# A change to a kernel

A Trainium2 kernel in Tile for eight cores. Each change is traced through the code before it is run; then its result is given, and at the end why.

## The inputs

From the reference program:

~~~python
kernel_name = 'mk_conv_attn_hybrid_d2_conv_nhwc128_90e233'
def setup_float32(seed: int = 0):
    np.random.seed(seed)
    _w = jnp.asarray
    def _rec_inputs():
        import jax
        import jax.numpy as jnp
        _gk = jax.random.key(0)
        x = -0.0005207 + 1.001 * jax.random.normal(jax.random.fold_in(_gk, 1), (4, 32, 128, 128), jnp.float32)
        return x
    x = _rec_inputs()
    def _L0_conv_setup():
        import jax, jax.numpy as jnp
        import numpy as np
        R = 2
        key = jax.random.key(0)
        k1, k2 = jax.random.split(key)
        x = jax.random.normal(k1, (4, 32, 128, 128), dtype=jnp.float32)
        gamma = jax.random.normal(k2, (1,), dtype=jnp.float32)
        return {'x': x, 'gamma': gamma}
    _L0_conv_all = _L0_conv_setup()
    _L0_conv_in = {k: v for k, v in _L0_conv_all.items() if k in ('gamma', )}
    del _L0_conv_all
    def _L1_attn_setup():
        import jax, jax.numpy as jnp
        import numpy as np
        B, N, D = (8, 8192, 128)
        H, KQ = (8, 64)
        key = jax.random.key(0)
        k1, k2, k3, k4 = jax.random.split(key, 4)
        std = 0.02
        x = jax.random.normal(k1, (B, N, D), dtype=jnp.float32)
        Wk = jax.random.normal(k2, (H, KQ, D), dtype=jnp.float32) * std
        Wq = jax.random.normal(k3, (H, KQ, D), dtype=jnp.float32) * std
        Wv = jax.random.normal(k4, (H, D, D), dtype=jnp.float32) * std
        return {'x': x, 'Wk': Wk, 'Wq': Wq, 'Wv': Wv}
    _L1_attn_all = _L1_attn_setup()
    _L1_attn_in = {k: v for k, v in _L1_attn_all.items() if k in ('Wk', 'Wq', 'Wv', )}
    del _L1_attn_all
    def _L1_ffn_setup():
        import jax, jax.numpy as jnp
        import numpy as np
        B, N, D, C, E, K = (8, 8192, 128, 128, 8, 2)
        key = jax.random.key(0)
        k0, k1, k2 = jax.random.split(key, 3)
        x = jax.random.normal(k0, (B, N, D), dtype=jnp.float32)
        router_w = jax.random.normal(k1, (D, E), dtype=jnp.float32) * 0.05
        router_b = jnp.zeros((E,), dtype=jnp.float32)
        expert_w = jax.random.normal(k2, (E, D, C), dtype=jnp.float32) * (1.0 / np.sqrt(D))
        expert_b = jnp.zeros((E, C), dtype=jnp.float32)
        return {'x': x, 'router_w': router_w, 'router_b': router_b, 'expert_w': expert_w, 'expert_b': expert_b}
    _L1_ffn_all = _L1_ffn_setup()
    _L1_ffn_in = {k: v for k, v in _L1_ffn_all.items() if k in ('router_w', 'router_b', 'expert_w', 'expert_b', )}
    del _L1_ffn_all
    return {
        "x": x,
        "L0_conv_gamma": _L0_conv_in["gamma"],
        "L1_attn_Wk": _L1_attn_in["Wk"],
        "L1_attn_Wq": _L1_attn_in["Wq"],
        "L1_attn_Wv": _L1_attn_in["Wv"],
        "L1_ffn_router_w": _L1_ffn_in["router_w"],
        "L1_ffn_router_b": _L1_ffn_in["router_b"],
        "L1_ffn_expert_w": _L1_ffn_in["expert_w"],
        "L1_ffn_expert_b": _L1_ffn_in["expert_b"],
    }
def setup_inputs():
    return {k: jnp.asarray(v).astype(jnp.bfloat16) for k, v in setup_float32(0).items()}
~~~

## The kernel

This version passes the check below. Parts that the changes do not touch are left out, as marked.

~~~python
from concourse import mybir, bass
from concourse.masks import make_identity
from concourse.replica_groups import get_cc_xor_peer_info
ACT = mybir.ActivationFunctionType
ALU = mybir.AluOpType
AX = mybir.AxisListType
ET = mybir.EngineType
f32 = mybir.dt.float32
bf16 = mybir.dt.bfloat16
N_ARMS = 512
CHUNKS = [(0, 4), (4, 3), (7, 3), (10, 2), (12, 2), (14, 2)]
def input_shard_spec():
    return {"x": (("core_a", "core_b"), None, "hbm", None)}
def peer(arm, xor):
    return get_cc_xor_peer_info(arm.logical, xor, node_id_4=arm.node_id_4)
def kernel(tc, ins, outs):
    nc = tc.nc
    out = outs[0]
    x = ins["x"]
    with (
        tc.manual_schedule(engines={ET.PE, ET.Activation, ET.DVE, ET.SP, ET.Pool}),
        tc.sbuf_pool(name="sb", bufs=1) as sb,
        tc.sbuf_pool(name="wk", bufs=4) as wk,
    ):
        T = sb.tile([128, 16, 128], bf16, name="T")
# ... lines 26 to 30 left out
        gam = sb.tile([128, 1], bf16, name="gam")
        wq = sb.tile([128, 4, 128], bf16, name="wq")
        wk_ = sb.tile([128, 4, 128], bf16, name="wk_")
        wv = sb.tile([128, 8, 128], bf16, name="wv")
        we = sb.tile([128, 8, 128], bf16, name="we")
        wr = sb.tile([128, 8], bf16, name="wr")
        rb = sb.tile([128, 8], bf16, name="rb")
        kb = sb.tile([32, 4, 128], bf16, name="kb")
        xres = sb.tile([128, 2, 8, 128], bf16, name="xres")
        ident = sb.tile([128, 128], bf16, name="ident")
        make_identity(nc, ident[:])
        nc.gpsimd.memset(kb[:], 0.0)
        qT = sb.tile([128, 16, 130], bf16, name="qT")
        qTp = sb.tile([128, 16, 130], bf16, name="qTp")
        qn = sb.tile([128, 16, 128], bf16, name="qn")
        qnp = sb.tile([128, 16, 128], bf16, name="qnp")
        nc.gpsimd.memset(qT[:, :, 128:130], 1.0)
        onesb = sb.tile([128, 1], bf16, name="onesb")
        nc.vector.memset(onesb[:], 1.0)
        mone = sb.tile([128, 1], f32, name="mone")
        nc.vector.memset(mone[:], -1.0)
        epsc = sb.tile([128, 1], f32, name="epsc")
        nc.vector.memset(epsc[:], 1e-5)
        cmat = sb.tile([128, 128], bf16, name="cmat")
        gamf = sb.tile([128, 1], f32, name="gamf")
        idg = sb.tile([128, 128], bf16, name="idg")
        rbf = sb.tile([128, 8], f32, name="rbf")
        def late_loads():
            nc.sync.dma_start(out=gam[:], in_=ins["L0_conv_gamma"][:].unsqueeze(0).broadcast_to([128, 1]))
            nc.sync.dma_start(out=wq[:], in_=ins["L1_attn_Wq"][:].rearrange("(j a) k d -> (a k) j d", a=2))
            nc.sync.dma_start(out=wk_[:], in_=ins["L1_attn_Wk"][:].rearrange("(j a) k d -> (a k) j d", a=2))
            nc.sync.dma_start(out=wv[:], in_=ins["L1_attn_Wv"][:].rearrange("h e d -> e h d"))
            nc.sync.dma_start(out=we[:], in_=ins["L1_ffn_expert_w"][:].rearrange("e d c -> d e c"))
            nc.sync.dma_start(out=wr[:], in_=ins["L1_ffn_router_w"][:, :])
            nc.sync.dma_start(out=rb[:], in_=ins["L1_ffn_router_b"][:].unsqueeze(0).broadcast_to([128, 8]))
            for k in range(4):
                nc.sync.dma_start(out=kb[k * 8:(k + 1) * 8, k, :], in_=ins["L1_ffn_expert_b"][:, :])
            xr = x[0].rearrange("c (e f h r) w -> e f r c h w", e=2, f=2, r=2)
            for e in range(2):
                for f in range(2):
                    for r in range(2):
                        p0 = f * 64 + r * 32
                        nc.sync.dma_start(out=xres[p0:p0 + 32, e], in_=xr[e, f, r])
        Mpeer = sb.tile([128, 128], bf16, name="Mpeer")
        every = sb.tile([128, 8, 16, 128], bf16, name="every")
        Mb = sb.tile([128, 128], bf16, name="Mb")
        T1p = sb.tile([128, 8, 4, 256], bf16, name="T1p")
        mine = sb.tile([128, 16, 128], bf16, name="mine")
        x1 = sb.tile([128, 2, 8, 128], bf16, name="x1")
        x1s = sb.tile([128, 2, 8, 128], bf16, name="x1s")
        x1sT = sb.tile([128, 2048], bf16, name="x1sT")
        idv = ident[:].rearrange("p (f r c) -> p f r c", f=2, r=2)
        def tokcols(t, e, h):
            return t.rearrange("p (h r e f c) -> p h e f r c", h=2, r=2, e=2, f=2, c=32)[:, h, e]
        with tc.collective(
            replica_groups=[list(range(8))],
            shared_outs=[qnp[:], qTp[:], Mpeer[:], T1p[:], every[:]],
            sems=5 + len(CHUNKS),
        ) as cc:
            st = sb.tile([128, 6, 16], f32, name="st")
            mv = sb.tile([128, 16], f32, name="mv")
            dm = sb.tile([128, 16], f32, name="dm")
            rstd = sb.tile([128, 16], f32, name="rstd")
            def gv(t, A, h):
                if A == 0:
                    return t.rearrange("p (e a g) -> p a e g", e=2, a=2)[:, 0]
                return t.rearrange("p (e a q h) -> p a h e q", e=2, a=2, q=2)[:, 1, h]
            def slots(A, h, xp):
                r = []
                for q in range(2):
                    for e in range(2):
                        for g in ((0, 1) if A == 0 else (h,)):
                            src = None
                            if xp is not None:
                                src = xp[q][:, e, g, :] if A == 0 else xp[h, q][:, e, :]
                            r.append((e, 4 * A + 2 * q + g, src))
                return r
            def ln_stats(A, h, xp):
                for e, s, src in slots(A, h, xp):
                    if src is None:
                        src = x1[:, e, s, :]
                    nc.vector.bn_stats(st[:, :, e * 8 + s], src)
            def ln_agg(A, h):
                mvv, dmv = gv(mv[:], A, h), gv(dm[:], A, h)
                nc.vector.tensor_tensor(dmv, gv(st[:, 1], A, h), gv(st[:, 4], A, h), ALU.subtract)
                nc.vector.tensor_tensor(mvv, gv(st[:, 2], A, h), gv(st[:, 5], A, h), ALU.add)
                nc.vector.tensor_tensor(dmv, dmv, dmv, ALU.mult)
                nc.vector.scalar_tensor_tensor(mvv, dmv, 32.0, mvv, ALU.mult, ALU.add)
            def ln_rstd(A, h):
                mvv = gv(mv[:], A, h)
                nc.scalar.activation(mvv, mvv, ACT.Ln, scale=1.0 / 128, bias=epsc[:])
                nc.scalar.activation(gv(rstd[:], A, h), mvv, ACT.Exp, scale=-0.5)
            def ln_apply(A, h, xp, n_act):
                sl = slots(A, h, xp)
                for i, (e, s, src) in enumerate(sl):
                    if src is None:
                        src = x1[:, e, s, :]
                    r = rstd[:, e * 8 + s:e * 8 + s + 1]
                    if i < len(sl) - n_act:
                        nc.vector.tensor_scalar(x1s[:, e, s, :], src, r, None, ALU.mult)
                    else:
                        nc.scalar.activation(x1s[:, e, s, :], src, ACT.Copy, scale=r)
            def xt_pe(A, tp, hs=(0, 1)):
                for h in hs:
                    for q in range(2):
                        for e in range(2):
                            nc.tensor.transpose(tokcols(tp[:, q * 512:(q + 1) * 512], e, h), x1s[:, e, 4 * A + 2 * q + h, :], ident[:])
# ... lines 138 to 141 left out
            ):
                pS_ctx = tc.psum_pool(name="pS", bufs=2)
                pS = pS_ctx.__enter__()
                def bank(name, dt=f32):
                    return pa.tile([128, 512 if dt == f32 else 1024], dt, name=name, tag="a")
                Tv = T[:].rearrange("p (q h r) (w s) -> p q r s h w", q=4, h=2, r=2, s=2)
                d2 = sb.tile([128, 16], f32, name="d2")
                ri = sb.tile([128, 16], f32, name="ri")
                qs = sa.tile([128, 16, 128], bf16, name="qs")
                tps, tns = {}, {}
                def pos_pe(q):
                    tp = bank(f"tp{q}", bf16)
                    for rr in range(4):
                        for h in range(2):
                            nc.tensor.transpose(tp[h * 64:(h + 1) * 64, rr * 128:(rr + 1) * 128],
                                                Tv[:, q, rr % 2, rr // 2, h], ident[:])
                    tps[q] = tp
                def pos_evac(q):
                    nc.vector.tensor_copy(qT[:, q * 4:q * 4 + 4, 0:128].rearrange("p b (r c) -> p b r c", r=4),
                                          tps[q][:, 0:512].rearrange("p (r b c) -> p b r c", r=4, b=4))
                def pos_sq(q, act):
                    for b in range(4):
                        t = q * 4 + b
                        jk = sp.tile([128, 128], bf16, name=f"jk{t}", tag="jk")
                        if b % 2 == 0 or not act:
                            nc.vector.tensor_tensor_reduce(out=jk[:], in0=qT[:, t, 0:128], in1=qT[:, t, 0:128], op0=ALU.mult,
                                                           op1=ALU.add, scale=1.0, scalar=0.0, accum_out=d2[:, t:t + 1])
                        else:
                            nc.scalar.activation(jk[:], qT[:, t, 0:128], ACT.Square, accum_out=d2[:, t:t + 1])
                def pos_ri(q):
                    g = slice(q * 4, q * 4 + 4)
                    nc.scalar.activation(ri[:, g], d2[:, g], ACT.Ln)
                    nc.scalar.activation(ri[:, g], ri[:, g], ACT.Exp, scale=-0.5)
                def pos_scale(q, act):
                    for b in range(4):
                        t = q * 4 + b
                        if b % 2 == 0 or not act:
                            nc.vector.tensor_scalar(qs[:, t, :], qT[:, t, 0:128], ri[:, t:t + 1], None, ALU.mult)
                        else:
                            nc.scalar.activation(qs[:, t, :], qT[:, t, 0:128], ACT.Copy, scale=ri[:, t:t + 1])
                def pos_tn(q):
                    tn = bank(f"tn{q}", bf16)
                    for b in range(4):
                        nc.tensor.transpose(tn[:, b * 128:(b + 1) * 128], qs[:, q * 4 + b, :], ident[:])
                    tns[q] = tn
                def pos_out(q, act=False):
                    dst = qn[:, q * 4:q * 4 + 4, :].rearrange("p a b -> p (a b)")
                    if act:
                        nc.scalar.copy(dst, tns[q][:, 0:512])
                    else:
                        nc.vector.tensor_copy(dst, tns[q][:, 0:512])
# ... lines 193 to 206 left out
                pos_evac(2)
                pos_evac(3)
                late_loads()
                own = list(range(16))
                halves = [[("o", t) for t in own] + [("p", t) for t in range(8, 16)] + [("p", t) for t in range(8)],
                          [("o", t) for t in range(8, 16)] + [("p", t) for t in range(8, 16)]]
                steps = [(A, k) for A in range(2) for k in halves[A]]
                Ss = {}
                qB = qn[:, 8:16, :].rearrange("p a (i x) -> p i a x", i=4)
                T1o = sa.tile([128, 8, 4, 256], bf16, name="T1o")
                T1x = sa.tile([128, 8, 4, 256], bf16, name="T1x")
                PBo = sa.tile([128, 8, 4, 256], bf16, name="PBo")
                PBp = sa.tile([128, 8, 4, 256], bf16, name="PBp")
                def score(i):
                    A, (src, t) = steps[i]
                    Sp = pS.tile([128, 1024], f32, name=f"S{i}", tag="S")
                    kt = qn[:, t, :] if src == "o" else qnp[:, t, :]
                    for j in range(2):
                        if A == 0:
                            rhs = qn[:, j * 4:j * 4 + 4, :].rearrange("p a b -> p (a b)")
                        else:
                            rhs = qB[:, 2 * j:2 * j + 2]
                        nc.tensor.matmul(Sp[:, j * 512:(j + 1) * 512], kt, rhs, start=True, stop=True)
                    Ss[i] = Sp
                def mirror(PT, src, a):
                    T1 = T1o if src == "o" else T1x
                    dst = T1[:].rearrange("p b j (a x) -> p a (b j) x", a=8)[:, a]
                    nc.vector.transpose(out=dst, in_=PT[:].rearrange("p (m y) -> p m y", y=32))
                def spread(T1, PB):
                    for i in range(4):
                        for j in range(4):
                            nc.sync.dma_start(out=PB[j * 32:(j + 1) * 32, :, i, :], in_=T1[i * 32:(i + 1) * 32, :, j, :])
                def exchange_p():
                    for arm in tc.SwitchCoreId([ET.Pool], n=N_ARMS):
                        p = peer(arm, 1)
                        cc.remote_dma(T1p[:], T1x[:], remote_sem=cc.sems[3], pid=p.peer_pid,
                                      routing_id=p.peer_routing_id, dma_engine_mask=p.peer_dma_mask)
                    cc.wait_inc(cc.sems[3], 16, acquire=[T1p[:]])
                    spread(T1p, PBp)
                def exchange():
                    for arm in tc.SwitchCoreId([ET.Pool], n=N_ARMS):
                        p = peer(arm, 1)
                        cc.remote_dma(qnp[:], qn[:], remote_sem=cc.sems[0], pid=p.peer_pid,
                                      routing_id=p.peer_routing_id, dma_engine_mask=p.peer_dma_mask)
                        cc.remote_dma(qTp[:], qT[:], remote_sem=cc.sems[1], pid=p.peer_pid,
                                      routing_id=p.peer_routing_id, dma_engine_mask=p.peer_dma_mask)
                    cc.wait_inc(cc.sems[0], 16, acquire=[qnp[:]])
                    cc.wait_inc(cc.sems[1], 16, acquire=[qTp[:]])
                Wd = {}
                def center(w, n):
                    s = sb.tile([128, n], f32, name=f"cs_{w.name}")
                    nc.vector.tensor_reduce(s[:], w[:], AX.X, ALU.add)
                    nc.vector.tensor_scalar(s[:], s[:], 1.0 / 128, None, ALU.mult)
                    o = sb.tile([128, n, 128], bf16, name=f"c_{w.name}")
                    nc.vector.tensor_tensor(o[:], w[:], s[:].unsqueeze(2).broadcast_to([128, n, 128]), ALU.subtract)
                    return o
                AT = sb.tile([128, 8, 128], bf16, name="AT")
                WvT = sb.tile([128, 1024], bf16, name="WvT")
                Wc = sb.tile([128, 1024], bf16, name="Wc")
                Rx = sb.tile([128, 9], bf16, name="Rx")
                def consts():
                    nc.vector.tensor_copy(gamf[:], gam[:])
                    nc.vector.tensor_copy(rbf[:], rb[:])
                    nc.vector.tensor_scalar(cmat[:], ident[:], -1.0 / 128, None, ALU.add)
                    nc.vector.tensor_scalar(idg[:], ident[:], gamf[:], None, ALU.mult)
                def w_center():
                    Wd["q"], Wd["k"], Wd["v"] = center(wq, 4), center(wk_, 4), center(wv, 8)
                def w_at(h2):
                    ps = bank(f"at{h2}")
                    for i in range(4):
                        pr = slice(64 * h2, 64 * h2 + 64)
                        nc.tensor.matmul(ps[:, i * 128:(i + 1) * 128], Wd["k"][pr, i, :], Wd["q"][pr, i, :], start=True, stop=True)
                    nc.vector.tensor_copy(AT[:, h2 * 4:h2 * 4 + 4, :].rearrange("p a b -> p (a b)"), ps[:])
                def w_vt():
                    ps = bank("wvt", bf16)
                    for h in range(8):
                        nc.tensor.transpose(ps[:, h * 128:(h + 1) * 128], Wd["v"][:, h, :], ident[:])
                    nc.vector.tensor_copy(WvT[:], ps[:])
                def w_c(j):
                    ps = bank(f"wc{j}")
                    nc.tensor.matmul(ps[:], cmat[:], we[:].rearrange("p e c -> p (e c)")[:, j * 512:(j + 1) * 512], start=True, stop=True)
                    nc.vector.tensor_copy(Wc[:, j * 512:(j + 1) * 512], ps[:])
                def w_r():
                    ps = bank("wr_")
                    nc.tensor.matmul(ps[:, 0:8], cmat[:], wr[:], start=True, stop=True)
                    nc.vector.tensor_copy(Rx[:, 0:8], ps[:, 0:8])
                    nc.vector.tensor_copy(Rx[:, 8:9], onesb[:])
                xqs = {}
                def post_scale(A, banks):
                    w = 3
                    if A not in xqs:
                        xqs[A] = (sb.tile([128, 8, 128], bf16, name=f"xq{A}"), sb.tile([128, 8], f32, name=f"rc{A}"))
                    xq, rc = xqs[A]
                    av = [a[:, 0:390].rearrange("p (a b) -> p a b", b=130) for a in accs[A]]
                    us = [(j, slice(w * j, min(w * j + w, 8)), min(w, 8 - w * j)) for j in banks]
                    for i in range(len(us) + 1):
                        if i < len(us):
                            j, u, n = us[i]
                            nc.vector.reciprocal(rc[:, u], av[j][:, 0:n, 128])
                        if i > 0:
                            j, u, n = us[i - 1]
                            nc.vector.tensor_tensor(xq[:, u, :], av[j][:, 0:n, 0:128],
                                                    rc[:, u].unsqueeze(2).broadcast_to([128, n, 128]), ALU.mult)
                def post_a(q):
                    t = bank(f"xpA{q}")
                    xp = t[:].rearrange("p (e h w) -> p e h w", e=2, h=2)
                    nc.tensor.matmul(xp, ident[:], xres[:, :, 2 * q:2 * q + 2, :], start=True, stop=False)
                    for hq in range(4):
                        f = hq % 2
                        for s_ in range(2):
                            o = xp[f * 64:f * 64 + 64, hq // 2].rearrange("p h (w s) -> p s (h w)", s=2)[:, s_]
                            nc.tensor.matmul(o, xqs[0][0][:, q * 4 + hq, s_ * 64:s_ * 64 + 64], idg[:],
                                             start=False, stop=(hq >= 2 and s_ == 1))
                    nc.vector.tensor_copy(x1[:, :, 2 * q:2 * q + 2, :], xp)
                def post_b_res(xp, h):
                    for q in range(2):
                        nc.tensor.matmul(xp[h, q], ident[:], xres[:, :, 4 + 2 * q + h, :], start=(h == 1 or q == 0), stop=False)
                def post_b(xp, i):
                    h, v = i // 2, i % 2
                    idx = idg[:].rearrange("p (e f x) -> p f e x", e=2, f=2)
                    for q in range(2):
                        for f in range(2):
                            for s_ in range(2):
                                o = xp[h, q][f * 64:f * 64 + 64].rearrange("p e (v x s) -> p v s e x", v=2, s=2)[:, v, s_]
                                nc.tensor.matmul(o, xqs[1][0][:, 2 * i + q, s_ * 64:s_ * 64 + 64], idx[:, f],
                                                 start=False, stop=(v == 1 and s_ == 1 and (q == 1 or h == 1)))
                fill = {
# ... lines 334 to 336 left out
                    3: [lambda: pos_tn(2), lambda: pos_out(2)],
                    4: [lambda: pos_tn(3), lambda: pos_out(3)],
                    5: [exchange],
                    18: [lambda: spread(T1o, PBo)],
                    24: [exchange_p, consts, w_center],
                    33: [lambda: w_c(0)], 34: [lambda: w_c(1)], 35: [w_r], 36: [lambda: w_at(0)], 37: [lambda: w_at(1)], 38: [w_vt],
                    40: [lambda: post_a(0)],
                    42: [lambda: post_a(1)],
                    43: [lambda: ln_stats(0, 0, None), lambda: ln_agg(0, 0)],
                    47: [lambda: ln_rstd(0, 0), lambda: ln_apply(0, 0, None, 0)],
                }
                accs = {}
                score(0)
                score(1)
                def av_mm(A, u, lhsT, V, first, last):
                    w = 3
                    nc.tensor.matmul(accs[A][u // w][:, (u % w) * 130:(u % w) * 130 + 129], lhsT, V,
                                     start=(first and u % w == 0), stop=(last and (u % w == w - 1 or u == 7)))
                def vals(src, t):
                    return qT[:, t, 0:129] if src == "o" else qTp[:, t, 0:129]
                for i, (A, (src, t)) in enumerate(steps):
                    first = i in (0, 32)
                    if first:
                        accs[A] = [bank(f"av{A}_{j}") for j in range(3)]
                    PT = sp.tile([128, 1024], bf16, name=f"PT{i}", tag="PT", bufs=6)
                    nc.scalar.activation(PT[:], Ss.pop(i)[:], ACT.Exp, bias=mone[:])
                    if A == 0 and t >= 8:
                        mirror(PT, src, t - 8)
                    for fn in fill.get(i, []):
                        fn()
                    if i + 2 < len(steps):
                        score(i + 2)
                    for u in range(8 if i < 47 else 0):
                        av_mm(A, u, PT[:, u * 128:(u + 1) * 128], vals(src, t), first, i == 31)
                    if i == 31:
                        post_scale(0, (0, 1, 2))
                def mirrored(us, srcs="op"):
                    for src in srcs:
                        PB = PBo if src == "o" else PBp
                        for t in range(8):
                            for u in us:
                                av_mm(1, u, PB[:, t, u // 2, (u % 2) * 128:(u % 2 + 1) * 128], vals(src, t), False, src == "p" and t == 7)
                pS_ctx.__exit__(None, None, None)
                with tc.psum_pool(name="pX", bufs=4) as pX:
                    def xbank(name):
                        return pX.tile([128, 512], f32, name=name, tag="x")
                    def v4(t):
                        return t[:].rearrange("p (e h w) -> p e h w", e=2, h=2)
# ... lines 385 to 388 left out
                    G = xbank("G")
                    def warm(n):
                        for _ in range(n):
                            nc.tensor.matmul(wt[:, 0:128], ident[:], ident[:], start=True, stop=True)
                    def gram(A, h):
                        sl = slots(A, h, None)
                        for n, (e, sg, _) in enumerate(sl):
                            t = x1s[:, e, sg, :]
                            nc.tensor.matmul(G[:, 0:128], t, t, start=(A == 0 and n == 0), stop=(A == 1 and h == 1 and n == 3))
                    def post_evac(h):
                        for q in range(2):
                            nc.scalar.copy(x1[:, :, 4 + 2 * q + h, :], xpB[h, q])
                    def t2_res(j, hs):
                        A, q = j // 2, j % 2
                        for h in hs:
                            for e in range(2):
                                nc.tensor.matmul(tokcols(tps[j][:], e, h), x1[:, e, 4 * A + 2 * q + h, :], idv,
                                                 start=(h == 0 and e == 0), stop=False)
                    def xt_evac(h):
                        nc.vector.tensor_copy(x1sT[:, 1024:2048].rearrange("p (q h t) -> p q h t", q=2, h=2)[:, :, h],
                                              xtB[:, 0:1024].rearrange("p (q h t) -> p q h t", q=2, h=2)[:, :, h])
                    xtA = bank("xtA", bf16)
                    mirrored((0, 1, 2), "o")
                    for u in range(8):
                        av_mm(1, u, PT[:, u * 128:(u + 1) * 128], vals(*steps[47][1]), False, False)
                    mirrored((0, 1, 2), "p")
                    post_scale(1, (0,))
                    xt_pe(0, xtA)
                    for q in range(2):
                        nc.vector.tensor_copy(x1sT[:, q * 512:(q + 1) * 512], xtA[:, q * 512:(q + 1) * 512])
                    mirrored((3, 4, 5))
                    post_b_res(xpB, 0)
                    post_b_res(xpB, 1)
                    post_b(xpB, 0)
                    post_scale(1, (1,))
                    gram(0, 0)
                    mirrored((6, 7), "o")
                    post_b(xpB, 1)
                    post_b(xpB, 2)
                    ln_stats(1, 0, xpB)
                    ln_agg(1, 0)
                    ln_rstd(1, 0)
                    ln_apply(1, 0, xpB, 4)
                    mirrored((6, 7), "p")
                    post_scale(1, (2,))
                    tps = {j: bank(f"t2p{j}") for j in range(2)}
                    t2_res(0, (0, 1))
                    post_b(xpB, 3)
# ... lines 437 to 450 left out
                    Gb = sb.tile([128, 128], bf16, name="Gb")
# ... lines 452 to 456 left out
                    t2_res(3, (0,))
                    post_evac(1)
                    if True:
                        T1f = T1o[:].rearrange("p b j x -> p (b j x)")
                        def small(name, dt=f32):
                            return pX.tile([128, 512 if dt == f32 else 1024], dt, name=name, tag="x")
                        def ybank(name):
                            return bank(name)
# ... lines 465 to 480 left out
                        for arm in tc.SwitchCoreId([ET.Pool], n=N_ARMS):
                            p = peer(arm, 1)
                            cc.remote_dma(Mpeer[:], Mb[:], remote_sem=cc.sems[2], pid=p.peer_pid,
                                          routing_id=p.peer_routing_id, dma_engine_mask=p.peer_dma_mask)
                        cc.wait_inc(cc.sems[2], 16, acquire=[Mpeer[:]])
                        t2T = T1f[:, 1024:3072].rearrange("p (a b) -> p a b", b=128)
                        sqT = T1f[:, 3072:5120].rearrange("p (a b) -> p a b", b=128)
# ... lines 488 to 492 left out
                        def t2_evac(j):
                            d = t2T[:, j * 4:j * 4 + 4, :].rearrange("p a b -> p (a b)")
                            if j % 2 == 0:
                                nc.vector.tensor_copy(d, tps[j][:])
                            else:
                                nc.scalar.copy(d, tps[j][:])
                        def t2_sq(j):
                            d = t2T[:, j * 4:j * 4 + 4, :].rearrange("p a b -> p (a b)")
                            dq = sqT[:, j * 4:j * 4 + 4, :].rearrange("p a b -> p (a b)")
                            if j % 2 == 0:
                                nc.vector.tensor_tensor(dq, d, d, ALU.mult)
                            else:
                                nc.scalar.activation(dq, tps[j][:], ACT.Square)
                        m2 = sb.tile([128, 16], f32, name="m2")
                        r2 = sb.tile([128, 16], f32, name="r2")
                        top = sb.tile([128, 16], f32, name="top")
                        rr2 = sb.tile([128, 16], f32, name="rr2")
                        lg = sb.tile([128, 16, 8], f32, name="lg")
                        ex = sb.tile([128, 16, 8], f32, name="ex")
                        l2 = sb.tile([128, 16, 8], f32, name="l2")
                        ww = sb.tile([128, 16, 8], f32, name="ww")
                        wb = sb.tile([128, 16, 8], bf16, name="wb")
                        def router_mm(H):
                            for k in range(8 * H, 8 * H + 8):
                                nc.tensor.matmul(RPs[H][:, k - 8 * H, 0:9], t2T[:, k, :], Rx[:], start=True, stop=True)
                            for k in range(8 * H, 8 * H + 8):
                                nc.tensor.matmul(RPs[H][:, k - 8 * H, 9:10], sqT[:, k, :], onesb[:], start=True, stop=True)
# ... lines 520 to 523 left out
                            def b8(t):
                                return t.unsqueeze(2).broadcast_to([128, 8, 8])
# ... lines 526 to 530 left out
                            def rs():
                                nc.scalar.activation(m, m, ACT.Ln, scale=1.0 / 128, bias=epsc[:])
                                nc.scalar.activation(r, m, ACT.Exp, scale=-0.5)
# ... lines 534 to 537 left out
                            def ex_():
                                tt(e, l, b8(tp_), ALU.subtract)
                                nc.scalar.activation(e, e, ACT.Exp)
# ... lines 541 to 549 left out
                        def router_b(H):
                            ks = slice(8 * H, 8 * H + 8)
                            nc.gpsimd.tensor_tensor(wb[:, ks], ex[:, ks], top[:, ks].unsqueeze(2).broadcast_to([128, 8, 8]), ALU.mult)
                        wT = sb.tile([32, 4, 128], bf16, name="wT")
                        def bias_prep(H):
                            wt_ps = small(f"wtp{H}", bf16)
                            for j in range(2):
                                k = 8 * H + 4 * j
                                nc.tensor.transpose(wt_ps[0:32, j * 128:(j + 1) * 128], wb[:, k:k + 4, :].rearrange("p a b -> p (a b)"), ident[:])
                            nc.scalar.copy(wT[:, 2 * H:2 * H + 2].rearrange("p a b -> p (a b)"), wt_ps[0:32, 0:256])
                        Ys, prs, ops = {}, {}, {}
                        chunk_of = {k: ci for ci, (k0, kn) in enumerate(CHUNKS) for k in range(k0, k0 + kn)}
                        def get_op(ci):
                            if ci not in ops:
                                ops[ci] = small(f"op{ci}")
                            return ops[ci]
                        def ymm(k):
                            Ys[k] = []
                            for j in range(2):
                                y = ybank(f"y{k}_{j}")
                                nc.tensor.matmul(y[:], t2T[:, k, :], Wc[:, j * 512:(j + 1) * 512], start=True, stop=True)
                                Ys[k].append(y)
                            ci = chunk_of[k]
                            j = k - CHUNKS[ci][0]
                            nc.tensor.matmul(get_op(ci)[:, j * 128:(j + 1) * 128], t2T[:, k, :], ident[:], start=(j == 0), stop=False)
                        NEV = 2
                        ysb = T1f[:, 5120:8192].rearrange("p (a b) -> p a b", b=1024)
                        def yevac(k, j):
                            nc.scalar.copy(ysb[:, k, j * 512:(j + 1) * 512], Ys[k][j][:])
                        def prod(k):
                            pr = wk.tile([128, 1024], bf16, name=f"pr{k}", tag="pr")
                            y0, y1 = Ys.pop(k)
                            prs[k] = pr
                            def io(e):
                                c = slice(e * 128, (e + 1) * 128)
                                if k < NEV:
                                    src = ysb[:, k, c]
                                else:
                                    src = (y0, y1)[e // 4][:, (e % 4) * 128:(e % 4 + 1) * 128]
                                return pr[:, c], src, ww[:, k, e:e + 1]
# ... lines 590 to 608 left out
                            nc.gpsimd.tensor_tensor(pr[:, 128:384], pr[:, 128:384], pr[:, 640:896], ALU.add)
                        def red(k, op, j, last):
                            o = op[:, j * 128:(j + 1) * 128]
                            es = list(range(8)) if k < NEV else [3, 0, 7, 1, 2]
                            for e in es:
                                nc.tensor.matmul(o, ident[:], prs[k][:, e * 128:(e + 1) * 128], start=False, stop=(last and e == es[-1]))
                        def bias(ci):
                            k0, kn = CHUNKS[ci]
                            k = k0
                            while k < k0 + kn:
                                n = min(k0 + kn, (k // 4 + 1) * 4) - k
                                nc.tensor.matmul(ops[ci][:, (k - k0) * 128:(k - k0 + n) * 128], wT[:, k // 4, :],
                                                 kb[:, k % 4:k % 4 + n, :].rearrange("p a b -> p (a b)"), start=False, stop=False)
                                k += n
                        def hot(n):
                            for _ in range(n):
                                nc.tensor.matmul(get_op(1)[:], ident[:], Wc[:, 0:512], start=True, stop=True)
# ... lines 626 to 683 left out
                        for ci, (k0, kn) in enumerate(CHUNKS):
# ... lines 685 to 704 left out
                            for arm in tc.SwitchCoreId([ET.Pool], n=N_ARMS):
                                r = arm.logical % 8
                                if r:
# ... lines 708 to 714 left out
                                    if ci == len(CHUNKS) - 1:
                                        cc.wait_inc(cc.sems[5 + ci], bin(p.peer_dma_mask).count("1") * len(CHUNKS),
                                                    acquire_for_writing=[mine[:]], block_collective=True)
                                else:
                                    cnt = 0
                                    for q in range(1, 8):
                                        cnt += bin(get_cc_xor_peer_info(arm.logical ^ q, q, node_id_4=arm.node_id_4).peer_dma_mask).count("1")
                                    cc.wait_inc(cc.sems[4 + ci], cnt, acquire=[every[:, :, k0:k0 + kn, :]])
                            stores(k0, kn)
~~~

## The check

Each version is built for the chip and then run in the instruction-level simulator with its race detector on. The run must end, and the outputs must be finite and agree with the reference within bounds. A version can fail by a data race, a semaphore race, a deadlock, NaN or inf, wrong values, a read of memory that it has not written, or a refusal by the build. The simulator fills memory that was never written with NaN and refuses most reads of bytes that still belong to an earlier tile. Tile gives a tile its slot at its first write; tiles of one tag take their slots in the order in which the code first writes them, while other ready work may be reordered; a deadlock over slots is found when the kernel is built.

## Change 1, to the kernel above

~~~diff
--- before.py
+++ after.py
@@ -74,7 +74,8 @@
         Mpeer = sb.tile([128, 128], bf16, name="Mpeer")
         every = sb.tile([128, 8, 16, 128], bf16, name="every")
         Mb = sb.tile([128, 128], bf16, name="Mb")
-        T1p = sb.tile([128, 8, 4, 256], bf16, name="T1p")
+        PBp = sb.tile([128, 2, 4, 4, 256], bf16, name="PBp")
+        PQp = [sb.tile([128, 4, 4, 128], bf16, name=f"PQp{A}") for A in range(2)]
         mine = sb.tile([128, 16, 128], bf16, name="mine")
         x1 = sb.tile([128, 2, 8, 128], bf16, name="x1")
         x1s = sb.tile([128, 2, 8, 128], bf16, name="x1s")
@@ -84,8 +85,8 @@
             return t.rearrange("p (h r e f c) -> p h e f r c", h=2, r=2, e=2, f=2, c=32)[:, h, e]
         with tc.collective(
             replica_groups=[list(range(8))],
-            shared_outs=[qnp[:], qTp[:], Mpeer[:], T1p[:], every[:]],
-            sems=5 + len(CHUNKS),
+            shared_outs=[qnp[:], qTp[:], Mpeer[:], PBp[:], PQp[0][:], PQp[1][:], every[:]],
+            sems=7 + len(CHUNKS),
         ) as cc:
             st = sb.tile([128, 6, 16], f32, name="st")
             mv = sb.tile([128, 16], f32, name="mv")
@@ -207,42 +208,67 @@
                 pos_evac(2)
                 pos_evac(3)
                 late_loads()
-                own = list(range(16))
-                halves = [[("o", t) for t in own] + [("p", t) for t in range(8, 16)] + [("p", t) for t in range(8)],
-                          [("o", t) for t in range(8, 16)] + [("p", t) for t in range(8, 16)]]
+                def full(src, t):
+                    return ((src, t, 0), (src, t, 1))
+                def pair(src, t):
+                    return ((src, t, 1), (src, t + 1, 1))
+                halves = [[full("o", t) for t in range(4)] + [pair("o", 4), pair("o", 6)] + [full("o", t) for t in range(8, 16)]
+                          + [full("p", t) for t in range(4)] + [full("p", t) for t in range(8, 16)] + [pair("p", 4), pair("p", 6)],
+                          [full("p", t) for t in range(8, 12)] + [full("o", t) for t in range(8, 12)]
+                          + [pair("p", 12), pair("p", 14), pair("o", 12), pair("o", 14)]]
                 steps = [(A, k) for A in range(2) for k in halves[A]]
+                NA, NS = len(halves[0]), len(steps)
                 Ss = {}
-                qB = qn[:, 8:16, :].rearrange("p a (i x) -> p i a x", i=4)
-                T1o = sa.tile([128, 8, 4, 256], bf16, name="T1o")
-                T1x = sa.tile([128, 8, 4, 256], bf16, name="T1x")
-                PBo = sa.tile([128, 8, 4, 256], bf16, name="PBo")
-                PBp = sa.tile([128, 8, 4, 256], bf16, name="PBp")
+                T1o = sa.tile([128, 2, 4, 4, 256], bf16, name="T1o")
+                T1x = sa.tile([128, 2, 4, 4, 256], bf16, name="T1x")
+                PBo = sa.tile([128, 2, 4, 4, 256], bf16, name="PBo")
+                TQo = sa.tile([128, 4, 4, 128], bf16, name="TQo")
+                TQx = qs[:].rearrange("p (j b) z -> p j b z", j=4)
+                PQo = sa.tile([128, 4, 4, 128], bf16, name="PQo")
                 def score(i):
-                    A, (src, t) = steps[i]
+                    A, halves_ = steps[i]
                     Sp = pS.tile([128, 1024], f32, name=f"S{i}", tag="S")
-                    kt = qn[:, t, :] if src == "o" else qnp[:, t, :]
-                    for j in range(2):
-                        if A == 0:
-                            rhs = qn[:, j * 4:j * 4 + 4, :].rearrange("p a b -> p (a b)")
-                        else:
-                            rhs = qB[:, 2 * j:2 * j + 2]
-                        nc.tensor.matmul(Sp[:, j * 512:(j + 1) * 512], kt, rhs, start=True, stop=True)
+                    for j, (src, t, v) in enumerate(halves_):
+                        kt = qn[:, t, :] if src == "o" else qnp[:, t, :]
+                        t0 = 8 * A + 4 * v
+                        nc.tensor.matmul(Sp[:, j * 512:(j + 1) * 512], kt, qn[:, t0:t0 + 4, :].rearrange("p a (i x) -> p i a x", i=4),
+                                         start=True, stop=True)
                     Ss[i] = Sp
                 def mirror(PT, src, a):
                     T1 = T1o if src == "o" else T1x
-                    dst = T1[:].rearrange("p b j (a x) -> p a (b j) x", a=8)[:, a]
+                    dst = T1[:].rearrange("p v j b (a x) -> p a (v j b) x", a=8)[:, a]
                     nc.vector.transpose(out=dst, in_=PT[:].rearrange("p (m y) -> p m y", y=32))
-                def spread(T1, PB):
+                def mirror_q(PT, src, a):
+                    T1 = TQo[:] if src == "o" else TQx
+                    dst = T1.rearrange("p j b (a x) -> p a (j b) x", a=4)[:, a]
+                    nc.vector.transpose(out=dst, in_=PT[:, 512:1024].rearrange("p (m y) -> p m y", y=32))
+                def spread():
                     for i in range(4):
                         for j in range(4):
-                            nc.sync.dma_start(out=PB[j * 32:(j + 1) * 32, :, i, :], in_=T1[i * 32:(i + 1) * 32, :, j, :])
-                def exchange_p():
+                            nc.sync.dma_start(out=PBo[j * 32:(j + 1) * 32, :, i].rearrange("p v b z -> p v (b z)"),
+                                              in_=T1o[i * 32:(i + 1) * 32, :, j].rearrange("p v b z -> p v (b z)"))
+                def spread_q():
+                    for i in range(4):
+                        for j in range(4):
+                            nc.sync.dma_start(out=PQo[j * 32:(j + 1) * 32, i].rearrange("p b z -> p (b z)"),
+                                              in_=TQo[i * 32:(i + 1) * 32, j].rearrange("p b z -> p (b z)"))
+                def send_spread(src, dst, sem, whole):
                     for arm in tc.SwitchCoreId([ET.Pool], n=N_ARMS):
                         p = peer(arm, 1)
-                        cc.remote_dma(T1p[:], T1x[:], remote_sem=cc.sems[3], pid=p.peer_pid,
-                                      routing_id=p.peer_routing_id, dma_engine_mask=p.peer_dma_mask)
-                    cc.wait_inc(cc.sems[3], 16, acquire=[T1p[:]])
-                    spread(T1p, PBp)
+                        pieces = []
+                        for i in range(4):
+                            for j in range(4):
+                                si, di = slice(i * 32, i * 32 + 32), slice(j * 32, j * 32 + 32)
+                                sap = src[si, :, j].rearrange("p v b z -> p v (b z)") if whole else src[si, j].rearrange("p b z -> p (b z)")
+                                dap = dst[di, :, i].rearrange("p v b z -> p v (b z)") if whole else dst[di, i].rearrange("p b z -> p (b z)")
+                                pieces.append(([sap], [bass.Dst(dap, rid=p.peer_routing_id, pnc=p.peer_pid, write_sem=sem.sem)]))
+                        cc.remote_dma_fused([bass.RemoteDMATransfer(dma_engine_mask=p.peer_dma_mask, pieces=pieces)])
+                        cnt = bin(get_cc_xor_peer_info(arm.logical ^ 1, 1, node_id_4=arm.node_id_4).peer_dma_mask).count("1")
+                        cc.wait_inc(sem, cnt, acquire=[dst])
+                def exchange_p():
+                    send_spread(T1x[:], PBp[:], cc.sems[3], True)
+                def exchange_q(A):
+                    send_spread(TQx, PQp[A][:], cc.sems[5 + len(CHUNKS) + A], False)
                 def exchange():
                     for arm in tc.SwitchCoreId([ET.Pool], n=N_ARMS):
                         p = peer(arm, 1)
@@ -311,12 +337,14 @@
                     t = bank(f"xpA{q}")
                     xp = t[:].rearrange("p (e h w) -> p e h w", e=2, h=2)
                     nc.tensor.matmul(xp, ident[:], xres[:, :, 2 * q:2 * q + 2, :], start=True, stop=False)
-                    for hq in range(4):
-                        f = hq % 2
-                        for s_ in range(2):
-                            o = xp[f * 64:f * 64 + 64, hq // 2].rearrange("p h (w s) -> p s (h w)", s=2)[:, s_]
-                            nc.tensor.matmul(o, xqs[0][0][:, q * 4 + hq, s_ * 64:s_ * 64 + 64], idg[:],
-                                             start=False, stop=(hq >= 2 and s_ == 1))
+                    idx = idg[:].rearrange("p (e f x) -> p f e x", e=2, f=2)
+                    for i in range(4):
+                        h, v = i // 2, i % 2
+                        for f in range(2):
+                            for s_ in range(2):
+                                o = xp[f * 64:f * 64 + 64, :, h].rearrange("p e (v x s) -> p v s e x", v=2, s=2)[:, v, s_]
+                                nc.tensor.matmul(o, xqs[0][0][:, 4 * q + i, s_ * 64:s_ * 64 + 64], idx[:, f],
+                                                 start=False, stop=(i == 3 and s_ == 1))
                     nc.vector.tensor_copy(x1[:, :, 2 * q:2 * q + 2, :], xp)
                 def post_b_res(xp, h):
                     for q in range(2):
@@ -337,45 +365,75 @@
                     3: [lambda: pos_tn(2), lambda: pos_out(2)],
                     4: [lambda: pos_tn(3), lambda: pos_out(3)],
                     5: [exchange],
-                    18: [lambda: spread(T1o, PBo)],
-                    24: [exchange_p, consts, w_center],
-                    33: [lambda: w_c(0)], 34: [lambda: w_c(1)], 35: [w_r], 36: [lambda: w_at(0)], 37: [lambda: w_at(1)], 38: [w_vt],
-                    40: [lambda: post_a(0)],
-                    42: [lambda: post_a(1)],
-                    43: [lambda: ln_stats(0, 0, None), lambda: ln_agg(0, 0)],
-                    47: [lambda: ln_rstd(0, 0), lambda: ln_apply(0, 0, None, 0)],
+                    6: [spread_q],
+                    15: [spread],
+                    18: [lambda: exchange_q(0)],
+                    20: [consts, w_center],
+                    26: [exchange_p],
+                    29: [lambda: w_c(0)], 30: [lambda: w_c(1), w_r], 31: [lambda: w_at(0)], 32: [lambda: w_at(1), lambda: exchange_q(1)], 33: [w_vt],
+                    34: [lambda: post_a(0)],
+                    36: [lambda: post_a(1), spread_q],
+                    37: [lambda: ln_stats(0, 0, None), lambda: ln_agg(0, 0)],
+                    39: [lambda: ln_rstd(0, 0), lambda: ln_apply(0, 0, None, 0)],
                 }
                 accs = {}
                 score(0)
                 score(1)
-                def av_mm(A, u, lhsT, V, first, last):
-                    w = 3
-                    nc.tensor.matmul(accs[A][u // w][:, (u % w) * 130:(u % w) * 130 + 129], lhsT, V,
-                                     start=(first and u % w == 0), stop=(last and (u % w == w - 1 or u == 7)))
+                av_n = {}
+                def av_mm(A, u, lhsT, V):
+                    j, w = u // 3, u % 3
+                    n = av_n[A, j] = av_n.get((A, j), 0) + 1
+                    nc.tensor.matmul(accs[A][j][:, w * 130:w * 130 + 129], lhsT, V, start=(n == 1), stop=(n == 32 * min(3, 8 - 3 * j)))
                 def vals(src, t):
                     return qT[:, t, 0:129] if src == "o" else qTp[:, t, 0:129]
-                for i, (A, (src, t)) in enumerate(steps):
-                    first = i in (0, 32)
-                    if first:
+                def uq(A, v, i):
+                    return 4 * v + i if A == 0 else 2 * i + v
+                def av_step(i, PT):
+                    A, hs = steps[i]
+                    for c in range(8):
+                        src, t, v = hs[c // 4]
+                        av_mm(A, uq(A, v, c % 4), PT[:, c * 128:(c + 1) * 128], vals(src, t))
+                def mirrored_q(A, src, iq):
+                    PQ = PQo if src == "o" else PQp[A]
+                    for b in range(4):
+                        for i in iq:
+                            av_mm(A, uq(A, 0, i), PQ[:, i, b, :], vals(src, 8 * A + 4 + b))
+                late_m = {}
+                for i, (A, hs) in enumerate(steps):
+                    if i in (0, NA):
                         accs[A] = [bank(f"av{A}_{j}") for j in range(3)]
-                    PT = sp.tile([128, 1024], bf16, name=f"PT{i}", tag="PT", bufs=6)
+                    PT = sp.tile([128, 1024], bf16, name=f"PT{i}", tag="PT", bufs=7)
                     nc.scalar.activation(PT[:], Ss.pop(i)[:], ACT.Exp, bias=mone[:])
-                    if A == 0 and t >= 8:
-                        mirror(PT, src, t - 8)
-                    for fn in fill.get(i, []):
+                    src, t, v = hs[0]
+                    m = []
+                    if v == 0:
+                        if t // 8 == A:
+                            m = [lambda PT=PT, src=src, t=t: mirror_q(PT, src, t % 8)]
+                        else:
+                            m = [lambda PT=PT, src=src, t=t: mirror(PT, src, t - 8)]
+                    if i < 4:
+                        late_m.setdefault(4 + i // 2, []).extend(m)
+                        m = []
+                    for fn in m:
                         fn()
-                    if i + 2 < len(steps):
+                    for fn in fill.get(i, []) + late_m.get(i, []):
+                        fn()
+                    if i + 2 < NS:
                         score(i + 2)
-                    for u in range(8 if i < 47 else 0):
-                        av_mm(A, u, PT[:, u * 128:(u + 1) * 128], vals(src, t), first, i == 31)
-                    if i == 31:
+                    if i == NA - 1:
+                        mirrored_q(0, "p", range(4))
+                    if i < NS - 1:
+                        av_step(i, PT)
+                    if i == 15:
+                        mirrored_q(0, "o", range(4))
+                    if i == NA - 1:
                         post_scale(0, (0, 1, 2))
                 def mirrored(us, srcs="op"):
                     for src in srcs:
                         PB = PBo if src == "o" else PBp
                         for t in range(8):
                             for u in us:
-                                av_mm(1, u, PB[:, t, u // 2, (u % 2) * 128:(u % 2 + 1) * 128], vals(src, t), False, src == "p" and t == 7)
+                                av_mm(1, u, PB[:, t // 4, u // 2, t % 4, (u % 2) * 128:(u % 2 + 1) * 128], vals(src, t))
                 pS_ctx.__exit__(None, None, None)
                 with tc.psum_pool(name="pX", bufs=4) as pX:
                     def xbank(name):
@@ -409,20 +467,24 @@
                                               xtB[:, 0:1024].rearrange("p (q h t) -> p q h t", q=2, h=2)[:, :, h])
                     xtA = bank("xtA", bf16)
                     mirrored((0, 1, 2), "o")
-                    for u in range(8):
-                        av_mm(1, u, PT[:, u * 128:(u + 1) * 128], vals(*steps[47][1]), False, False)
+                    av_step(NS - 1, PT)
                     mirrored((0, 1, 2), "p")
+                    mirrored_q(1, "p", (0, 1))
+                    mirrored_q(1, "o", (0, 1))
                     post_scale(1, (0,))
                     xt_pe(0, xtA)
                     for q in range(2):
                         nc.vector.tensor_copy(x1sT[:, q * 512:(q + 1) * 512], xtA[:, q * 512:(q + 1) * 512])
                     mirrored((3, 4, 5))
+                    mirrored_q(1, "p", (2,))
+                    mirrored_q(1, "o", (2,))
                     post_b_res(xpB, 0)
                     post_b_res(xpB, 1)
                     post_b(xpB, 0)
                     post_scale(1, (1,))
                     gram(0, 0)
                     mirrored((6, 7), "o")
+                    mirrored_q(1, "o", (3,))
                     post_b(xpB, 1)
                     post_b(xpB, 2)
                     ln_stats(1, 0, xpB)
@@ -430,6 +492,7 @@
                     ln_rstd(1, 0)
                     ln_apply(1, 0, xpB, 4)
                     mirrored((6, 7), "p")
+                    mirrored_q(1, "p", (3,))
                     post_scale(1, (2,))
                     tps = {j: bank(f"t2p{j}") for j in range(2)}
                     t2_res(0, (0, 1))
@@ -457,7 +520,7 @@
                     t2_res(3, (0,))
                     post_evac(1)
                     if True:
-                        T1f = T1o[:].rearrange("p b j x -> p (b j x)")
+                        T1f = T1o[:].rearrange("p v j b x -> p (v j b x)")
                         def small(name, dt=f32):
                             return pX.tile([128, 512 if dt == f32 else 1024], dt, name=name, tag="x")
                         def ybank(name):
~~~

### Trace

1. The diff, hunk by hunk.
 - Tiles: `T1p` goes. `PBp` [128,2,4,4,256] and two `PQp` [128,4,4,128] arrive in `sb`.
 - Collective: `shared_outs` follows; `sems` goes from 11 to 13.
 - Step list: 48 steps become 40, with `full` and `pair`. `score`, `mirror`, `spread` are rewritten; `mirror_q`, `spread_q`, `send_spread`, `exchange_q` are new. `TQx` is a view of `qs`; `TQo` and `PQo` are new.
 - `post_a`: new group layout.
 - Schedule: `fill` renumbered, `av_mm` counts its calls, PT `bufs` 6 to 7.
 - Tail: `mirrored` reindexed, `mirrored_q` calls added, `T1f` view renamed.

2. Step numbers. `halves[0]` holds o0-3 (0..3), pairs o4, o6 (4,5), o8-15 (6..13), p0-3 (14..17), p8-15 (18..25), pairs p4, p6 (26,27), so NA=28. `halves[1]` holds p8-11 (28..31), o8-11 (32..35) and four pairs (36..39), so NS=40.

3. Do the `stop` counts `32 * min(3, 8 - 3 * j)` come out? For A=0, v=0: 24 full steps plus 4 own and 4 peer from `mirrored_q`, 32 per u. For v=1: 24 plus 8 from pairs, 32. For A=1, v=0: 8 full, 16 `mirrored`, 8 `mirrored_q`, 32. For v=1: 8 full, 8 pairs, 16 mirrored, 32. Banks therefore total 96, 96 and 64, as the constant says. In the tail, bank 0 (u 0,1,2) gets `mirrored_q(1, ..., (0, 1))` before `post_scale(1, (0,))`; bank 1's u=4 is i=2; bank 2's u=6 is i=3. Each is complete before its evacuation.

4. Is one `start` per bank enough? For A=1, step 28, c=0..3 gives u=0,2,4,6: banks 0,0,1,2, with `n == 1` at u=0, 4 and 6. The PSUM page of the Trainium skill says a first matmul clears the bits of the whole bank on the quadrants written, and later ones overwrite where bits are clear. u=2 in bank 0 then overwrites fresh columns. Each bank is opened once, so no partial sum is lost.

5. Layout of scores. The rhs `"p a (i x) -> p i a x"` puts columns in order (v, i, a, x): chunk c is tiles 4v..4v+3 at positions 32i..32i+31. `mirror` transposes 32-blocks m=(v j b), the same order. T1[32I+x, v, j, b, a, y] holds key tile 8+a, position 32I+y, against query tile 4v+b, position 32j+x. After the spread, PB[32j+x, v, i, b, (a y)] has the new key on the partition. `PB[:, t // 4, u // 2, t % 4, ...]` picks tile t, i=u//2 and half u%2, agreeing with u=2i+v. Values are right.

6. `mirror_q` reads `PT[:, 512:1024]`, queries 8A+4..8A+7, keys 8A..8A+3, with a = t%8 in 0..3. Its spread form is used as `PQ[:, i, b, :]` with `vals(src, 8 * A + 4 + b)` into v=0. That is the missing symmetric quarter. For "p" the block goes to the peer, where the sender's tiles are "p". Right.

7. `post_a`: u=4q+i holds partitions (e, f, x), positions 32i+x, so h=i//2 and v=i%2. `idx[:, f]` selects (e, x); the output view `[:, v, s_]` is 64 partitions by 2 by 32, the form `post_b` already uses. The first identity matmul covers all 512 columns. Values close.

8. Order of fills. `late_m` runs mirrors of steps 0,1 at 4 and 2,3 at 5; PT0's slot is wanted again by PT7, after those reads. `spread_q` at 6 follows; `PQo` is read at 15. T1o is complete at 13, spread at 15. T1x is complete at 25, sent at 26. TQo is rewritten at 32..35 and spread at 36; the old spread was a plain `dma_start`, whose reads Tile orders. `score(6)`, the first reader of tile 8, is issued at step 4 after `pos_out(2)`. `accs[1]` first writes come at 28, after `post_scale(0, ...)` at 27. `w_c` starts at 29, one bank at a time, as before.

9. Semaphores: `cc.sems[5 + len(CHUNKS) + A]` is 11 or 12; the tail uses 4..9 to receive and 10 in `cc.sems[5 + ci]`. No number is shared. The wait `cnt` is a population count, as in the tail's receive. Whether 16 pieces, each naming `write_sem`, still add only one per engine is decided in lines left out; nothing is concluded from it.

10. Space: minus 16 KiB (old `PBp` in `sa`) plus 8 (`PQp`) plus 8 (`TQo`, `PQo`) plus 2 (PT) is about 2 KiB of growth. The lines that open the pools `sa` and `sp` are left out, so the total cannot be formed.

11. `TQx` is one buffer used twice. Earlier owner: `qs`, last read by `pos_tn(3)` at step 4; first `mirror_q` into it is at 14. Fine. Use one: written at 14..17, read by the send in `exchange_q(0)` at 18. Use two: `mirror_q` at 28..31 on the vector engine writes the same bytes. What orders the writes at 28 after the reads of the send? `send_spread` gives each piece only `write_sem=sem.sem` at the destination core. The following `cc.wait_inc(sem, cnt, acquire=[dst])` counts the peer's arrivals into this core's `PQp[0]`; it says nothing of this core's own send.

12. Could another chain supply the order? The peer's Pool waits on its semaphore 11, hence on this core's data, before it issues `exchange_p`; so this core's wait on `sems[3]` at 26 does imply its earlier send has landed. But that wait is on Pool and acquires `PBp`, first read in the tail. Step 28's `mirror_q` needs only PT28, from scores of qnp and qn. `mirrored_q(0, "p", ...)` at 27 needs `PQp[0]`, the peer's send. None of these reaches the completion of this core's own read.

13. Could Tile track the source by itself? The tail's sender waits `cc.sems[5 + ci]` for popcount times `len(CHUNKS)` with `acquire_for_writing=[mine[:]]`: there a send's source is handed back by an explicit counted wait. `send_spread` has no counterpart for `TQx`. The DMA page says a DMA's end is known only from its completion semaphore, so issue on Pool at 18 gives no ordering. The old `T1x`, `qn`, `qT` and `Mb` are not rewritten after their sends in the printed lines, so their lack of such a wait proves nothing.

14. Weighing: arithmetic, layout, flags and receive side close. The riskiest access is the step 28 `mirror_q` into `TQx` while `exchange_q(0)` may still be reading it; no printed line closes it. The forecast is a data race on `qs`, unless the fused send carries a local completion that Tile itself waits on. Piece counting on the semaphore is the lesser doubt.

Verdict before the run: it fails with a data race (chance of passing: 45 in 100).

### Result

The version was refused by the build.

~~~text
AssertionError: expected contiguous dims after the partition dim: ap=[[8192, 32], [4096, 2], [1, 1024]]
~~~

## Trying a fix

The message rejects `ap=[[8192, 32], [4096, 2], [1, 1024]]`: 32 partitions, each with two runs of 1024 elements 4096 apart. These are the pieces that the change builds in `send_spread` for `whole=True`. `T1x` and `PBp` are [128, 2, 4, 4, 256], so a row is 8192 elements, a step of `v` is 4096, and (b z) is 4 * 256 = 1024. Slicing `src[si, :, j]` or `dst[di, :, i]` keeps both `v` and leaves the other `j` or `i` between them. Both sides have this form, so the number does not tell source from destination. The `whole=False` pieces have one run of 4 * 128 = 512 elements and are sound. The repair has to give each fused piece one run, so each 32-row block becomes one piece per `v`. Moving `v` beside `b` would also do, but would split the merged (v j b) dimension that `mirror` writes. The local `spread` uses plain DMAs, not fused pieces.

~~~diff
--- before.py
+++ after.py
@@ -260,7 +260,8 @@
                             for j in range(4):
                                 si, di = slice(i * 32, i * 32 + 32), slice(j * 32, j * 32 + 32)
-                                sap = src[si, :, j].rearrange("p v b z -> p v (b z)") if whole else src[si, j].rearrange("p b z -> p (b z)")
-                                dap = dst[di, :, i].rearrange("p v b z -> p v (b z)") if whole else dst[di, i].rearrange("p b z -> p (b z)")
-                                pieces.append(([sap], [bass.Dst(dap, rid=p.peer_routing_id, pnc=p.peer_pid, write_sem=sem.sem)]))
+                                blocks = [(src[si, v, j], dst[di, v, i]) for v in range(2)] if whole else [(src[si, j], dst[di, i])]
+                                for sb_, db_ in blocks:
+                                    sap, dap = sb_.rearrange("p b z -> p (b z)"), db_.rearrange("p b z -> p (b z)")
+                                    pieces.append(([sap], [bass.Dst(dap, rid=p.peer_routing_id, pnc=p.peer_pid, write_sem=sem.sem)]))
                         cc.remote_dma_fused([bass.RemoteDMATransfer(dma_engine_mask=p.peer_dma_mask, pieces=pieces)])
                         cnt = bin(get_cc_xor_peer_info(arm.logical ^ 1, 1, node_id_4=arm.node_id_4).peer_dma_mask).count("1")
~~~

Each whole-buffer piece becomes [[8192, 32], [1, 1024]] on both sides, and the same bytes move in 32 pieces instead of 16. No tile grows. If the semaphore counts pieces and not engines, `cnt` is wrong, but the quarter send would show that too. The larger risk was hidden by the refusal: `mirror_q` at step 28 rewrites `TQx`, and no printed line orders it after the reads of `exchange_q(0)`. Chance of passing: 48 in 100.

The patched version passed the check.

The run confirms that 32 single-run pieces satisfy the build, and that the same `cnt` is accepted for 32 pieces and for the quarter send's 16. The patch cures the fault, moves the same bytes, adds no order and gives up nothing of the change. The race on `TQx` that the forecast called the larger risk was not reported; the run does not say what orders it. The patched version was not run on a chip.

## Why change 1 failed

The rule comes from the message: an SBUF operand of a fused remote piece, built as here, must be contiguous after the partition dim. The message names no call, but the patch changed only the fused pieces, and it passed. The plain DMAs are not held to the rule: `spread` keeps its two-run pattern through `nc.sync.dma_start` in the patched version. No run tried such a pattern in `cc.remote_dma`. Before the change the send was `cc.remote_dma(T1p[:], T1x[:], ...)`, whole tiles whose dims after the partition form one run, and the rearrangement was left to the local `spread`.

On a chip. The build refuses this version, so no program exists and nothing reaches a chip.

The trace in hindsight. The fault was missed at step 9, by omission and not by a false statement. It met the new `pieces.append` call and asked only how often `write_sem` is incremented. No step wrote out the strides of `sap` and `dap`. The send that was replaced passed whole tiles, so nothing printed showed a strided operand accepted by a remote transfer. That the fused remote send demands contiguity is known only from the message and the patched run.

Steps 11 to 13 forecast a race on `TQx`. The patched version still has `exchange_q(0)`, the later `mirror_q` and no printed local wait, and it passed the race detector. Step 13 leaned on the tail's `acquire_for_writing=[mine[:]]` as the way a source is handed back; that it is the only way was never established. Step 12 also treated `cc.wait_inc` as holding Pool ("before it issues"); by default it executes nothing, and later accesses to the acquired buffers wait. So the wait in `exchange_q(0)` did not hold back the issue of `exchange_p`, and the landing that step 12 inferred from it does not follow.

To carry over. For each piece of a fused remote send, above all where it replaces a send of whole tiles, write the [step, count] lists of source and destination from the tiles' shapes and check that the dims after the partition merge into one run.
